# A change to a kernel

A Trainium2 kernel in Tile for eight cores. Each change is traced through the code before it is run; then its result is given, and at the end why.

## The inputs

From the reference program:

~~~python
kernel_name = 'mk_conv_seq_d2_conv_nchw96_d1e003'
~~~

The reference program's inputs, by name, type and shape, before any split over the cores:

~~~text
x: bfloat16 [16, 96, 64, 64]
L0_conv_fc1_w: bfloat16 [96, 96]
L0_conv_fc1_b: bfloat16 [96]
L0_conv_fc1_s: bfloat16 [96]
L0_conv_fc1_t: bfloat16 [96]
L0_conv_ew: bfloat16 [192, 192]
L0_conv_eb: bfloat16 [192]
L0_conv_es: bfloat16 [192]
L0_conv_et: bfloat16 [192]
L0_conv_fc2_w: bfloat16 [96, 192]
L0_conv_fc2_b: bfloat16 [96]
L0_conv_fc2_s: bfloat16 [96]
L0_conv_fc2_t: bfloat16 [96]
L1_conv_w1: bfloat16 [576, 96]
L1_conv_g1: bfloat16 [576]
L1_conv_b1: bfloat16 [576]
L1_conv_m1: bfloat16 [576]
L1_conv_v1: bfloat16 [576]
L1_conv_wd: bfloat16 [576, 1, 3, 3]
L1_conv_gd: bfloat16 [576]
L1_conv_bd: bfloat16 [576]
L1_conv_md: bfloat16 [576]
L1_conv_vd: bfloat16 [576]
L1_conv_w2: bfloat16 [96, 576]
L1_conv_g2: bfloat16 [96]
L1_conv_b2: bfloat16 [96]
L1_conv_m2: bfloat16 [96]
L1_conv_v2: bfloat16 [96]
~~~

## The kernel

This version passes the check below.

~~~python
import concourse.tile as tile
import concourse.bass as bass
from concourse import mybir
AF = mybir.ActivationFunctionType
ALU = mybir.AluOpType
F32 = mybir.dt.float32
BF = mybir.dt.bfloat16
PSUM = bass.MemoryType.PSUM
EPS = 1e-5
NG = 18
BIG = 16384.0
NY = 5
COL = 0.513
LAT = dict(pe=0.2, act=0.11, dve=0.09, pool=0.1)
BIAS = 0.4
TOL = 0.2
SWITCH = 0.11
def input_shard_spec():
    return {"x": (("core_a", "core_b", "hbm"), None, None, None)}
class Step:
    def __init__(self, ops, deps=(), key=None, slots=(), mode=None, gate=None, need=0, follow=False):
        self.ops, self.deps, self.key, self.slots, self.mode, self.gate = ops, deps, key, slots, mode, gate
        self.need = need
        self.follow = follow
class Planner:
    def __init__(self, slots):
        self.free = dict(pe=0.0, act=0.0, dve=0.0, pool=0.0)
        self.slots = {k: [0.0] * n for k, n in slots.items()}
        self.ready = {}
        self.done = set()
        self.mode = None
        self.gens = []
    def add(self, gen, name, t0, dur, steps):
        g = [gen, (t0, dur / steps), None, name, 0]
        self.gens.append(g)
        self.step(g, None)
    def step(self, g, choice):
        try:
            g[2] = g[0].send(choice)
            g[4] += 1
        except StopIteration:
            self.done.add(g[3])
            self.gens.remove(g)
    def plan(self, st):
        t = 0.0
        for d in st.deps:
            t = max(t, self.ready[d])
        for tag in set(st.slots):
            n = max(st.slots.count(tag), st.need)
            t = max(t, self.slots[tag][n - 1])
        start, ahead, free, choice = 0.0, 0.0, dict(self.free), []
        for i, (e, d) in enumerate(st.ops):
            if e == "multi":
                f, es = dict(free), []
                for _ in range(d[0]):
                    e = "act" if max(t, f["act"]) + d[1] < max(t, f["dve"]) + d[2] + BIAS else "dve"
                    f[e] = max(t, f[e]) + (d[1] if e == "act" else d[2])
                    es.append(e)
                start = max(start, min(max(t, free[e]) for e in set(es)) - ahead)
                end = max(f[e] + LAT[e] for e in set(es))
                ahead += end - t
                free, t = f, end
                choice.append(es)
                continue
            if e == "sq":
                e = "dve" if max(t, free["dve"]) + d[1] + 0.8 < max(t, free["pool"]) + d[0] else "pool"
                d = d[e == "dve"]
            elif e == "any":
                e = "act" if free["act"] < free["dve"] + BIAS else "dve"
                d = d[0] if e == "act" else d[1]
            choice.append(e)
            if e == "pe" and st.mode and st.mode.split(">")[0] != self.mode:
                d += SWITCH
            b = max(t, free[e])
            start = max(start, b - ahead)
            ahead += d + LAT[e]
            free[e] = b + d
            t = free[e] + LAT[e]
        return start, t, free, choice
    def run(self):
        last = None
        while self.gens:
            cands = []
            forced = [g for g in self.gens if g is last and g[2].follow]
            for g in forced or self.gens:
                st = g[2]
                if any(d not in self.ready for d in st.deps) or (st.gate is not None and not st.gate()):
                    continue
                start, end, free, choice = self.plan(st)
                cost = start + (SWITCH if st.mode and st.mode.split(">")[0] != self.mode else 0.0)
                cands.append((cost, start - (g[1][0] + g[4] * g[1][1]), g, end, free, choice))
            assert cands, [g[3] for g in self.gens]
            first = min(c[0] for c in cands)
            best = max((c for c in cands if c[0] <= first + TOL), key=lambda c: c[1])[1:]
            _, g, end, free, choice = best
            st, last = g[2], g
            self.free = free
            if st.mode:
                self.mode = st.mode.split(">")[-1]
            for tag in st.slots:
                self.slots[tag].pop(0)
            for tag in st.slots:
                self.slots[tag].append(end)
            if st.key:
                self.ready[st.key] = end
            self.step(g, choice)
def pe(cols):
    return ("pe", cols * COL / 1000.0)
def act(n, bias=False):
    return ("act", 0.05 + n * 0.000833 + (0.094 if bias else 0.0))
def dve(n, per=1.04):
    return ("dve", 0.065 + n * per / 1000.0)
def either(n):
    return ("any", (act(n)[1], dve(n)[1]))
def kernel(tc, ins, outs):
    nc = tc.nc
    with (
        tc.tile_pool(name="const", bufs=1) as cp,
        tc.tile_pool(name="stage", bufs=2) as wp,
        tc.tile_pool(name="l0", bufs=2) as p0,
        tc.tile_pool(name="l1", bufs=2) as p1,
        tc.tile_pool(name="land", bufs=1, space=bass.MemoryType.DRAM) as dp,
        tc.tile_pool(name="sm", bufs=2, space=PSUM) as psm,
        tc.tile_pool(name="g", bufs=3, space=PSUM) as psg,
    ):
        K = dict(dp=dp, nc=nc, tc=tc, cp=cp, wp=wp, p0=p0, p1=p1, psm=psm, psg=psg)
        E = mybir.EngineType
        with tc.manual_schedule(engines={E.PE, E.Activation, E.DVE, E.Pool}):
            build(K, ins, outs)
def build(K, ins, outs):
    nc, tc, cp, wp = K["nc"], K["tc"], K["cp"], K["wp"]
    p0, p1, psm, psg = K["p0"], K["p1"], K["psm"], K["psg"]
    dp = K["dp"]
    V, A, G, T = nc.vector, nc.scalar, nc.gpsimd, nc.tensor
    def evac(e, out, in_):
        if e == "act":
            A.activation(out, in_, AF.Copy)
        else:
            V.tensor_copy(out=out, in_=in_)
    xa = cp.tile([97, 2, 4096], BF, name="xa")
    y = cp.tile([97, NY, 512], BF, name="y")
    x1 = [cp.tile([97, 68, 66], BF, name=f"x1_{b}") for b in range(2)]
    xd = ins["x"]
    def load_x(eng, b, r0, r1):
        eng.dma_start(out=xa[0:96, b, r0 * 64:r1 * 64], in_=xd[b, :, r0:r1, :].rearrange("c h w -> c (h w)"))
    def vecs(names, n, eng, nm, per=1):
        t = wp.tile([n, len(names), per], BF, name=nm, bufs=1)
        for i, k in enumerate(names):
            eng.dma_start(out=t[:, i, :], in_=ins[k][:].rearrange("(j p) -> p j", p=n))
        return t
    w1r = wp.tile([96, 96], BF, name="w1r", bufs=1)
    nc.sync.dma_start(out=w1r[:], in_=ins["L0_conv_fc1_w"][:, :])
    v1 = vecs(["L0_conv_fc1_" + k for k in "bst"], 96, A, "v1")
    load_x(nc.sync, 0, 0, 8)
    ve = wp.tile([96, 3, 2], BF, name="ve", bufs=1)
    ew = wp.tile([96, 2, 192], BF, name="ew", bufs=1)
    nc.sync.dma_start(out=ew[:], in_=ins["L0_conv_ew"][:, :].rearrange("(j p) c -> p j c", p=96))
    load_x(nc.sync, 0, 8, 24)
    w2r = wp.tile([96, 192], BF, name="w2r", bufs=1)
    nc.sync.dma_start(out=w2r[:], in_=ins["L0_conv_fc2_w"][:, :])
    load_x(nc.sync, 0, 24, 64)
    v2 = vecs(["L0_conv_fc2_" + k for k in "bst"], 96, nc.sync, "v2")
    warm = cp.tile([1, 8], F32, name="warm")
    V.memset(warm[:], 0.0)
    A.activation(warm[:], warm[:], AF.Gelu)
    idf = cp.tile([128, 128], F32, name="idf")
    idb = cp.tile([128, 128], BF, name="idb")
    trif = wp.tile([128, 128], F32, name="trif", bufs=1)
    pexp = cp.tile([128, 18], F32, name="pexp")
    onesr = cp.tile([1, 512], BF, name="onesr")
    ones_row = lambda n: onesr[:].unsqueeze(1).to_broadcast([1, n, 512])
    G.memset(idb[:], 0.0)
    G.affine_select(out=idb[:], in_=idb[:], pattern=[[-1, 128]], base=0, channel_multiplier=1,
                    compare_op=ALU.not_equal, fill=1.0)
    for i, k in enumerate(("eb", "es", "et")):
        nc.gpsimd.dma_start(out=ve[:, i, :], in_=ins["L0_conv_" + k][:].rearrange("(j p) -> p j", p=96))
    G.memset(idf[:], 0.0)
    G.affine_select(out=idf[:], in_=idf[:], pattern=[[-1, 128]], base=0, channel_multiplier=1,
                    compare_op=ALU.not_equal, fill=1.0)
    G.memset(trif[:], 1.0)
    G.affine_select(out=trif[:], in_=trif[:], pattern=[[1, 128]], base=0, channel_multiplier=-1,
                    compare_op=ALU.is_ge, fill=0.0)
    G.memset(pexp[:], -0.5)
    G.memset(onesr[:], 1.0)
    V.memset(xa[96:97, 0, 0:1024], 1.0)
    V.memset(y[96:97, 0:2, :], 1.0)
    ones96 = cp.tile([96, 1], BF, name="ones96")
    V.memset(ones96[:], 1.0)
    mhalf = cp.tile([96, 64], BF, name="mhalf")
    V.memset(mhalf[:], -0.5)
    inv8 = [cp.tile([128, 128], BF, name=f"inv8_{i}") for i in range(3)]
    for i in range(3):
        V.memset(inv8[i][:], 0.0)
    sel = cp.tile([128, 4, 96], BF, name="sel")
    V.memset(sel[:], 0.0)
    negd = cp.tile([128, 64], BF, name="negd")
    tmpd = cp.tile([128, 64], F32, name="tmpd")
    id64 = cp.tile([128, 64], BF, name="id64")
    nat = wp.tile([96, 2, 3, 97], BF, name="enat", bufs=1)
    V.memset(nat[:, :, 0, 96:97], 0.0)
    V.tensor_add(out=tmpd[:], in0=idf[:, 0:64], in1=idf[:, 64:128])
    V.tensor_scalar(out=negd[:], in0=tmpd[:], scalar1=-BIG, scalar2=None, op0=ALU.mult)
    V.tensor_copy(out=id64[:], in_=tmpd[:])
    W1T = cp.tile([97, 96], BF, name="W1T")
    w1n = wp.tile([96, 97], BF, name="w1n", bufs=1)
    V.tensor_scalar(out=w1n[:, 0:96], in0=w1r[:], scalar1=v1[:, 1, :], scalar2=None, op0=ALU.mult)
    V.scalar_tensor_tensor(out=w1n[:, 96:97], in0=v1[:, 0, :], scalar=v1[:, 1, :], in1=v1[:, 2, :], op0=ALU.mult,
                           op1=ALU.add)
    ps = psm.tile([128, 1024], BF, name="psw", tag="sm")
    T.transpose(ps[0:97, 0:96], w1n[:], idb[0:96, 0:96])
    A.activation(W1T[:], ps[0:97, 0:96], AF.Copy)
    U = cp.tile([128, 128], BF, name="U")
    W3 = cp.tile([97, 3, 192], BF, name="W3")
    Wzu = W3[:, 0:2, :].rearrange("p a c -> p (a c)")
    Wsf = W3[:, 2, :]
    def edge():
        ews = wp.tile([96, 2, 192], F32, name="ews", bufs=1)
        for j in range(2):
            yield Step([("dve", 0.65)], deps=("ve",), key=f"ews{j}")
            V.tensor_scalar(out=ews[:, j, :], in0=ew[:, j, :], scalar1=ve[:, 1, j:j + 1], scalar2=None, op0=ALU.mult)
            V.tensor_copy(out=nat[:, j, 0, 0:96], in_=ews[:, j, 96:192])
            V.tensor_sub(out=nat[:, j, 1, 0:96], in0=ews[:, j, 0:96], in1=ews[:, j, 96:192])
            V.tensor_copy(out=nat[:, j, 2, 0:96], in_=ews[:, j, 0:96])
            yield Step([("dve", 0.2)], deps=(f"ews{j}",), key=f"nat{j}")
            V.scalar_tensor_tensor(out=nat[:, j, 1, 96:97], in0=ve[:, 0, j:j + 1], scalar=ve[:, 1, j:j + 1],
                                   in1=ve[:, 2, j:j + 1], op0=ALU.mult, op1=ALU.add)
            V.tensor_copy(out=nat[:, j, 2, 96:97], in_=nat[:, j, 1, 96:97])
        yield Step([pe(900), act(576)], deps=("nat0", "nat1"), slots=("sm",), mode="full", key="W3")
        ps = psm.tile([128, 1024], BF, name="psw", tag="sm")
        for j in range(2):
            for i in range(3):
                T.transpose(ps[0:97, 192 * i + 96 * j:192 * i + 96 * j + 96], nat[:, j, i, :], idb[0:96, 0:96])
        A.activation(W3[:].rearrange("p a c -> p (a c)"), ps[0:97, 0:576], AF.Copy)
        yield Step([("dve", 0.9)], key="sel")
        for j in range(4):
            V.tensor_scalar(out=sel[:, j, :], in0=sel[:, j, :], scalar1=idf[:, j:j + 1], scalar2=idf[:, 4 + j:5 + j],
                            op0=ALU.add, op1=ALU.add)
        yield Step([("dve", 0.3)], key="U")
        V.memset(trif[0:64, 64:128], 0.0)
        V.scalar_tensor_tensor(out=U[:], in0=idf[:], scalar=16.0, in1=trif[:], op0=ALU.mult, op1=ALU.add)
    G.dma_start(out=xa[96:97, 0, 1024:4096].rearrange("p (a c) -> p a c", c=512), in_=ones_row(6))
    G.dma_start(out=y[96:97, 2:NY, :], in_=ones_row(NY - 2))
    W2T = cp.tile([128, 3, 96], BF, name="W2T")
    f2c = cp.tile([96, 1], F32, name="f2c")
    P = Planner(dict(sm=2, g=3))
    P.ready.update(w2=3.5, l1w=11.0, ve=1.0)
    L1W = {}
    def prep():
        w1raw = wp.tile([96, 6, 96], BF, name="w1raw", bufs=1)
        nc.sync.dma_start(out=w1raw[:], in_=ins["L1_conv_w1"][:, :].rearrange("(j p) c -> p j c", p=96))
        b1v = vecs(["L1_conv_" + k for k in ("g1", "b1", "m1", "v1")], 96, nc.sync, "b1v", 6)
        dvs = wp.tile([NG, 4, 32], BF, name="dvs", bufs=1)
        for i, k in enumerate(("gd", "bd", "md", "vd")):
            nc.sync.dma_start(out=dvs[:, i, :], in_=ins["L1_conv_" + k][:].rearrange("(g c) -> g c", c=32))
        wdr = wp.tile([128, NG, 9], BF, name="wdr", bufs=1)
        for q in range(4):
            nc.sync.dma_start(out=wdr[32 * q:32 * q + 32, :, :],
                              in_=ins["L1_conv_wd"][:, :, :, :].rearrange("(g c) o kh kw -> c g (o kh kw)", c=32))
        w2raw = wp.tile([96, 576], BF, name="w2raw", bufs=1)
        nc.sync.dma_start(out=w2raw[:], in_=ins["L1_conv_w2"][:, :])
        b2v = vecs(["L1_conv_" + k for k in ("g2", "b2", "m2", "v2")], 96, nc.sync, "b2v")
        load_x(nc.sync, 1, 0, 64)
        yield Step([("dve", 0.7)], deps=("w2",))
        w2n = wp.tile([96, 3, 128], BF, name="w2n", bufs=1)
        V.memset(w2n[:, 1:3, :], 0.0)
        V.tensor_scalar(out=w2n[:, 0, :], in0=w2r[:, 0:128], scalar1=v2[:, 1, :], scalar2=None, op0=ALU.mult)
        V.tensor_scalar(out=w2n[:, 1, 0:64], in0=w2r[:, 128:192], scalar1=v2[:, 1, :], scalar2=None, op0=ALU.mult)
        V.tensor_copy(out=w2n[:, 2, 64:128], in_=w2n[:, 1, 0:64])
        V.scalar_tensor_tensor(out=f2c[:], in0=v2[:, 0, :], scalar=v2[:, 1, :], in1=v2[:, 2, :], op0=ALU.mult,
                               op1=ALU.add)
        yield Step([pe(300), ("dve", 0.3)], slots=("sm",), mode="full", key="W2T")
        ps = psm.tile([128, 1024], BF, name="psw", tag="sm")
        for i in range(3):
            T.transpose(ps[:, 96 * i:96 * i + 96], w2n[:, i, :], idb[0:96, 0:96])
        V.tensor_copy(out=W2T[:].rearrange("p a c -> p (a c)"), in_=ps[:, 0:288])
        for b in range(2):
            yield Step([("pool", 0.4)])
            G.memset(x1[b][:, 0, :], 0.0)
            G.memset(x1[b][:, 65:68, :], 0.0)
            yield Step([("pool", 1.1)])
            G.memset(x1[b][:, 1:65, 0:1], 0.0)
            G.memset(x1[b][:, 1:65, 65:66], 0.0)
            G.dma_start(out=x1[b][96:97, 1:65, 1:65], in_=onesr[:, 0:64].unsqueeze(1).to_broadcast([1, 64, 64]))
        yield Step([("pool", 1.1)], key="ones1")
        G.dma_start(out=xa[96:97, 1, :].rearrange("p (a c) -> p a c", c=512), in_=ones_row(8))
        def rs(dst, g_t, v_t, np_, nf, key):
            vf = wp.tile([128, 18], F32, name="vf")
            V.tensor_scalar(out=vf[0:np_, 0:nf], in0=v_t, scalar1=EPS, scalar2=None, op0=ALU.add)
            yield Step([("pool", 0.3 + 0.175 * nf)], deps=(key + "a",), key=key + "b")
            G.tensor_tensor(out=vf[0:np_, 0:nf], in0=vf[0:np_, 0:nf], in1=pexp[0:np_, 0:nf], op=ALU.pow)
            yield Step([("dve", 1.0)], deps=(key + "b",), key=key)
            V.tensor_mul(out=dst, in0=vf[0:np_, 0:nf], in1=g_t)
        yield Step([("dve", 0.1)], deps=("l1w",), key="rsaa")
        E1T = cp.tile([97, 576], BF, name="E1T")
        s1 = wp.tile([96, 6], F32, name="s1", bufs=1)
        yield from rs(s1[:], b1v[:, 0, :], b1v[:, 3, :], 96, 6, "rsa")
        n1 = wp.tile([96, 6, 97], BF, name="n1", bufs=1)
        t1 = wp.tile([96, 6], F32, name="t1", bufs=1)
        G.tensor_tensor(out=n1[:, :, 0:96], in0=w1raw[:], in1=s1[:].unsqueeze(2).to_broadcast([96, 6, 96]), op=ALU.mult)
        V.tensor_mul(out=t1[:], in0=b1v[:, 2, :], in1=s1[:])
        V.tensor_sub(out=n1[:, :, 96:97], in0=b1v[:, 1, :].unsqueeze(2), in1=t1[:].unsqueeze(2))
        yield Step([("pool", 1.3)], key="n1")
        c = (yield Step([pe(600), either(576)], deps=("n1",), slots=("sm",), mode="full"))[1]
        ps = psm.tile([128, 1024], BF, name="psw", tag="sm")
        for j in range(6):
            T.transpose(ps[0:97, 96 * j:96 * j + 96], n1[:, j, :], idb[0:96, 0:96])
        evac(c, E1T[:], ps[0:97, 0:576])
        yield Step([("pool", 0.95)], key="dvq")
        dvq = wp.tile([NG, 4, 4, 32], BF, name="dvq", bufs=1)
        for q in range(4):
            G.tensor_copy(out=dvq[:, :, q, :], in_=dvs[:])
        yield Step([pe(512), ("dve", 0.15)], deps=("dvq",), slots=("sm",), mode="full")
        dvp = wp.tile([128, 4, NG], F32, name="dvp", bufs=1)
        ps = psm.tile([128, 1024], BF, name="psw", tag="sm")
        for i in range(4):
            T.transpose(ps[:, 18 * i:18 * i + 18], dvq[:, i, :, :].rearrange("g q c -> g (q c)"), idb[0:NG, 0:NG])
        V.tensor_copy(out=dvp[:].rearrange("p a g -> p (a g)"), in_=ps[:, 0:72])
        yield Step([("dve", 0.1)], key="rsba")
        sd = wp.tile([128, NG], F32, name="sd", bufs=1)
        yield from rs(sd[:], dvp[:, 0, :], dvp[:, 3, :], 128, NG, "rsb")
        td = cp.tile([128, NG], F32, name="td")
        tdm = wp.tile([128, NG], F32, name="tdm", bufs=1)
        V.tensor_mul(out=tdm[:], in0=dvp[:, 2, :], in1=sd[:])
        for t in range(2):
            for hh in range(2):
                r = slice(64 * hh, 64 * hh + 64)
                V.tensor_sub(out=td[r, t ^ hh::2], in0=dvp[r, 1, t::2], in1=tdm[r, t::2])
        wds = wp.tile([128, NG, 9], F32, name="wds", bufs=1)
        G.tensor_tensor(out=wds[:], in0=wdr[:], in1=sd[:].unsqueeze(2).to_broadcast([128, NG, 9]), op=ALU.mult)
        yield Step([("pool", 0.3)])
        cf = wp.tile([128, NG, 16], BF, name="cf", bufs=1)
        G.memset(cf[:], 0.0)
        for iy in range(2):
            for ix in range(2):
                r = slice(32 * (2 * iy + ix), 32 * (2 * iy + ix) + 32)
                yield Step([("pool", 1.1)])
                cv = cf[r].rearrange("p (g t) (da db oy ox) -> p g t da db oy ox", t=2, da=2, db=2, oy=2)
                wv = wds[r].rearrange("p (g t) (ky kx) -> p g t ky kx", t=2, ky=3)
                for t in range(2):
                    jy = iy ^ t
                    for (da, oy, ky) in ((slice(0, 2), jy, slice(0, 3, 2)),
                                         (slice(1 - jy, 2 - jy), 1 - jy, slice(1, 2))):
                        for (db, ox, kx) in ((slice(0, 2), ix, slice(0, 3, 2)),
                                             (slice(1 - ix, 2 - ix), 1 - ix, slice(1, 2))):
                            G.tensor_copy(out=cv[:, :, t, da, db, oy, ox], in_=wv[:, :, t, ky, kx])
        yield Step([("dve", 0.8)])
        m32 = wp.tile([128, 32], BF, name="m32", bufs=1)
        V.tensor_add(out=m32[:], in0=tmpd[:, 0:32], in1=tmpd[:, 32:64])
        cf2 = wp.tile([128, NG, 16, 2], BF, name="cf2", bufs=1)
        V.tensor_copy(out=cf2[:], in_=cf[:].unsqueeze(3).to_broadcast([128, NG, 16, 2]))
        m32p = m32[:].rearrange("p (c t) -> p c t", t=2).unsqueeze(1).to_broadcast([128, 16, 16, 2])
        DW = cp.tile([128, NG, 16, 32], BF, name="DW")
        L1W.update(E1T=E1T, DW=DW, td=td)
        for g in range(NG):
            (c,) = yield Step([("sq", (1.0, 0.35))], key=f"DW{g}")
            (V if c == "dve" else G).tensor_tensor(
                out=DW[:, g, :, :].rearrange("p o (c t) -> p o c t", t=2),
                in0=cf2[:, g, :, :].unsqueeze(2).to_broadcast([128, 16, 16, 2]), in1=m32p, op=ALU.mult)
        yield Step([("dve", 0.1)], key="rsca")
        s2 = wp.tile([96, 1], F32, name="s2", bufs=1)
        yield from rs(s2[:], b2v[:, 0, :], b2v[:, 3, :], 96, 1, "rsc")
        t2 = cp.tile([96, 1], F32, name="t2")
        V.tensor_mul(out=t2[:], in0=b2v[:, 2, :], in1=s2[:])
        V.tensor_sub(out=t2[:], in0=b2v[:, 1, :], in1=t2[:])
        pn = wp.tile([96, NG, 4, 32], BF, name="pn", bufs=1)
        for q in range(4):
            yield Step([("dve", 0.25)], key="pn")
            V.tensor_scalar(out=pn[:, :, q, :], in0=w2raw[:].rearrange("o (g c) -> o g c", c=32),
                            scalar1=s2[:], scalar2=None, op0=ALU.mult)
        P2T = cp.tile([128, NG, 96], BF, name="P2T")
        for g0 in range(0, NG, 6):
            c = (yield Step([pe(600), either(576)], deps=("pn",), slots=("sm",), mode="full", key="P2T"))[1]
            ps = psm.tile([128, 1024], BF, name="psw", tag="sm")
            for j in range(6):
                T.transpose(ps[:, 96 * j:96 * j + 96], pn[:, g0 + j, :, :].rearrange("o q c -> o (q c)"),
                            idb[0:96, 0:96])
            evac(c, P2T[:, g0:g0 + 6, :].rearrange("p g c -> p (g c)"), ps[:, 0:576])
        L1W.update(P2T=P2T, t2=t2)
    ST = {}
    def front(s):
        b, r0 = divmod(s, 8)
        k = lambda n: f"{n}{s}"
        xs = xa[:, b, r0 * 512:(r0 + 1) * 512]
        (c,) = (yield Step([pe(512), either(512)], slots=("sm",), mode="full", key=k("y"),
                           gate=lambda: s < 3 or f"front{s - 3}" in P.done))[1:]
        ps = psm.tile([128, 512], F32, name="psy", tag="sm")
        T.matmul(ps[0:96, :], W1T[:], xs, start=True, stop=True)
        evac(c, y[0:96, s % NY, :].rearrange("p (w r c) -> p r w c", w=8, r=8),
             ps[0:96, :].rearrange("p (r w c) -> p r w c", w=8, r=8))
        (c,) = yield Step([("sq", (1.12, 0.34))], deps=(k("y"),), key=k("ysq"))
        ysq = p0.tile([96, 512], BF, name="ysq", bufs=3)
        (V if c == "dve" else G).tensor_tensor(out=ysq[:], in0=y[0:96, s % NY, :], in1=y[0:96, s % NY, :], op=ALU.mult)
        zu = p0.tile([128, 4, 384], BF, name="zu", bufs=4)
        def zpart(j, c):
            ps = psm.tile([128, 512], F32, name="pszu", tag="sm")
            T.matmul(ps[:, 0:384], y[:, s % NY, 128 * j:128 * j + 128], Wzu, start=True, stop=True)
            evac(c, zu[:, j, :], ps[:, 0:384])
        def zstep(j):
            return Step([pe(384), either(384)], deps=(k("y"), "W3"), slots=("sm",), mode="full", key=k(f"zu{j}"),
                        gate=None if j else (lambda: s < 4 or f"back{s - 4}" in P.done))
        zpart(0, (yield zstep(0))[1])
        zpart(1, (yield zstep(1))[1])
        yield Step([pe(40), dve(4), ("pool", 1.4)], deps=(k("ysq"),), slots=("sm",), mode="full", key=k("inv"))
        pc = psm.tile([128, 512], F32, name="pss", tag="sm")
        for i in range(4):
            T.matmul(pc[:, i:i + 1], ysq[:, 128 * i:128 * i + 128], ones96[:], start=True, stop=True)
        ssc = p0.tile([128, 4], F32, name="ssc", bufs=3)
        V.tensor_scalar(out=ssc[:], in0=pc[:, 0:4], scalar1=1e-24, scalar2=None, op0=ALU.max)
        inv = p0.tile([128, 4], F32, name="inv", bufs=3)
        G.tensor_tensor(out=inv[:], in0=ssc[:], in1=pexp[:, 0:4], op=ALU.pow)
        i8 = inv8[s % 3]
        G.tensor_copy(out=i8[:, 0:4], in_=inv[:])
        G.tensor_tensor(out=i8[:, 4:8], in0=inv[:], in1=i8[:, 0:4], op=ALU.subtract)
        zpart(2, (yield zstep(2))[1])
        zpart(3, (yield zstep(3))[1])
        yield Step([pe(128), dve(128)], deps=(k("inv"),), slots=("sm",), mode="full", key=k("it"))
        pi = psm.tile([128, 1024], BF, name="psi", tag="sm")
        T.transpose(pi[:, 0:128], i8[:], idb[:])
        it = p0.tile([128, 128], BF, name="it", bufs=3)
        V.tensor_copy(out=it[:], in_=pi[:, 0:128])
        yield Step([pe(512), dve(512)], deps=(k("it"), "sel"), slots=("sm",), mode="full", key=k("xn"))
        pb = psm.tile([128, 512], F32, name="psb", tag="sm")
        for j in range(4):
            T.matmul(pb[0:96, 128 * j:128 * j + 128], sel[:, j, :], it[:], start=True, stop=True)
        xn = p0.tile([96, 512], BF, name="xn", bufs=3)
        V.tensor_tensor(out=xn[:], in0=pb[0:96, :], in1=y[0:96, s % NY, :], op=ALU.mult)
        (c,) = yield Step([("sq", (1.12, 0.34))], deps=(k("xn"),), key=k("xq"))
        xq = p0.tile([96, 512], BF, name="xq", bufs=3)
        (V if c == "dve" else G).tensor_tensor(out=xq[:], in0=xn[:], in1=xn[:], op=ALU.mult)
        yield Step([pe(768), ("dve", 1.07)], deps=(k("xq"),), slots=("sm",), mode="c64", key=k("rep"))
        ps = psm.tile([128, 512], F32, name="psr", tag="sm")
        for h in range(2):
            T.matmul(ps[64 * h:64 * h + 64, 0:256], idb[:, 0:64], negd[:].unsqueeze(1).to_broadcast([128, 4, 64]),
                     start=True, stop=False, skip_group_check=True)
        for q in range(2):
            for p in range(2):
                for h in range(2):
                    w = 4 * q + 2 * h + p
                    T.matmul(ps[64 * h:64 * h + 64, (2 * q + p) * 64:(2 * q + p) * 64 + 64],
                             xn[:, 64 * w:64 * w + 64], xn[:, 64 * w:64 * w + 64], start=False, stop=False,
                             skip_group_check=True)
        for h in range(2):
            T.matmul(ps[64 * h:64 * h + 64, 0:256], mhalf[:],
                     xq[:].rearrange("k (q h pi) -> k q h pi", q=2, h=2)[:, :, h, :], start=False, stop=True,
                     skip_group_check=True)
        rep = p0.tile([128, 256], BF, name="rep", bufs=3)
        m8 = p0.tile([128, 4, 8], F32, name="m8", bufs=3)
        for j in range(4):
            V.max(out=m8[:, j, :], in_=ps[:, 64 * j:64 * j + 64])
        for j in range(4):
            V.match_replace(out=rep[:, 64 * j:64 * j + 64], in_to_replace=m8[:, j, :],
                            in_values=ps[:, 64 * j:64 * j + 64], imm_value=BIG)
        yield Step([pe(256), dve(256)], deps=(k("rep"),), slots=("sm",), mode="full", key=k("mt"))
        pt = psm.tile([128, 1024], BF, name="pst2", tag="sm")
        for q in range(2):
            T.transpose(pt[:, 128 * q:128 * q + 128], rep[:, 128 * q:128 * q + 128], idb[:])
        mt = p0.tile([128, 256], BF, name="mt", bufs=3)
        V.tensor_scalar(out=mt[:], in0=pt[:, 0:256], scalar1=BIG / 2, scalar2=None, op0=ALU.is_ge)
        (c,) = (yield Step([pe(256), either(256)], deps=(k("mt"), "U"), slots=("sm",), mode="full", key=k("rk")))[1:]
        ps = psm.tile([128, 512], F32, name="psk", tag="sm")
        T.matmul(ps[:, 0:256], U[:], mt[:], start=True, stop=True)
        rk = p0.tile([128, 256], BF, name="rk", bufs=3)
        evac(c, rk[:], ps[:, 0:256])
        yield Step([("dve", 1.05)], deps=(k("rk"),), key=k("S"), gate=lambda: s < 2 or f"back{s - 2}" in P.done)
        S = p0.tile([128, 4, 8, 64], BF, name="S", bufs=2)
        for kk in range(8):
            V.tensor_scalar(out=S[:, :, kk, :], in0=rk[:].rearrange("j (b i) -> j b i", b=4),
                            scalar1=float(17 + kk), scalar2=None, op0=ALU.is_equal)
        ST[s] = (zu, S)
    idk = id64[:].unsqueeze(1).to_broadcast([128, 8, 64])
    def back(s):
        k = lambda n: f"{n}{s}"
        ys = y[:, s % NY, :]
        first = lambda: f"front{s}" in P.done and (s < 1 or f"back{s - 1}" in P.done) and (
            s < 2 or f"tail{s - 2}" in P.done)
        started = False
        for q in range(2):
            for h in range(2):
                qh = 2 * q + h
                yield Step([pe(1024), act(1024)], deps=(k("S"), k(f"zu{qh}")), slots=("g",), mode="r64",
                           key=k(f"gl{qh}"), gate=None if started else first, need=0 if h else 2, follow=h == 1)
                if not started:
                    started = True
                    zu, S = ST[s]
                    gl = p0.tile([128, 12, 512], BF, name="gl", bufs=2)
                    sl = p0.tile([128, 12, 64], BF, name="sl", bufs=2)
                    ST[s] = (gl, sl)
                ps = psg.tile([128, 2, 512], F32, name="pg", tag="g")
                for p in range(2):
                    r = slice(64 * p, 64 * p + 64)
                    T.matmul(ps[:, p, :], zu[r, qh, 0:128], S[r, qh, :, :], start=True, stop=False)
                for p in range(2):
                    r = slice(64 * p, 64 * p + 64)
                    T.matmul(ps[:, p, :], zu[r, qh, 192:320], idk[r], start=False, stop=True)
                A.activation(gl[:, 4 * q + 2 * h:4 * q + 2 * h + 2, :], ps[:], AF.Gelu)
        for q in range(2):
            yield Step([pe(1024), act(1024)], slots=("g",), mode="r64c64", key=k(f"gl{4 + q}"), need=0 if q else 2,
                       follow=q == 1)
            ps = psg.tile([128, 2, 512], F32, name="pg", tag="g")
            for (c0, one_hot, st) in ((128, True, True), (320, False, False)):
                for h in range(2):
                    for p in range(2):
                        r = slice(64 * p, 64 * p + 64)
                        T.matmul(ps[64 * h:64 * h + 64, p, :], zu[r, 2 * q + h, c0:c0 + 64],
                                 S[r, 2 * q + h, :, :] if one_hot else idk[r], start=st, stop=not st)
            A.activation(gl[:, 8 + 2 * q:10 + 2 * q, :], ps[:], AF.Gelu)
        yield Step([pe(768), act(768)], slots=("g",), mode="c64", key=k("sl"))
        ps = psg.tile([128, 2, 512], F32, name="pg", tag="g")
        for h in range(2):
            T.matmul(ps[64 * h:64 * h + 64, 0, :], Wsf[:, 64 * h:64 * h + 64], ys, start=True, stop=True)
        for h in range(2):
            T.matmul(ps[64 * h:64 * h + 64, 1, 0:256], Wsf[:, 128:192],
                     ys.rearrange("k (q h pi) -> k q h pi", q=2, h=2)[:, :, h, :], start=True, stop=True)
        A.activation(sl[:].rearrange("p a i -> p (a i)"), ps[:].rearrange("p a i -> p (a i)")[:, 0:768], AF.Gelu)
    def tail(s):
        b, r0 = divmod(s, 8)
        k = lambda n: f"{n}{s}"
        gate = lambda: f"back{s}" in P.done and (s < 1 or f"tail{s - 1}" in P.done)
        hm = None
        for i, (b0, b1) in enumerate(((0, 4), (4, 8), (8, 12))):
            for n in (256, 128, 64):
                dk = {0: (k("gl0"), k("gl1")), 4: (k("gl2"), k("gl3")), 8: (k("gl4"), k("gl5"))}[b0]
                yield Step([dve(4 * n, 0.52)], deps=dk + ("W2T",), gate=gate)
                if hm is None:
                    gl, sl = ST.pop(s)
                    hm = p0.tile([128, 12, 64], BF, name="hm")
                V.tensor_tensor(out=gl[:, b0:b1, 0:n], in0=gl[:, b0:b1, 0:n], in1=gl[:, b0:b1, n:2 * n], op=ALU.max)
        yield Step([dve(768, 0.52)], deps=(k("sl"),), key=k("hm"))
        V.tensor_tensor(out=hm[:], in0=gl[:, :, 0:64], in1=sl[:], op=ALU.max)
        hf = hm[:].rearrange("p a i -> p (a i)")
        yield Step([pe(1024), dve(512)], deps=(k("hm"),), slots=("sm",), mode="full", key=k("x1_"))
        ps = psm.tile([128, 512], F32, name="psf", tag="sm")
        o = ps[0:96, :].rearrange("o (r wc) -> o r wc", r=8)
        T.matmul(o, W2T[:, 0, :], hf[:, 0:512].rearrange("k (w r c) -> k r w c", w=8, r=8), start=True, stop=False,
                 skip_group_check=True)
        for q in range(2):
            for h in range(2):
                c0 = 8 * (4 * q + 2 * h)
                T.matmul(o[:, :, c0:c0 + 16], W2T[:, 1 + h, :],
                         hf[:, 512 + 128 * q:640 + 128 * q].rearrange("k (p r c) -> k r p c", p=2, r=8),
                         start=False, stop=(q == 1 and h == 1), skip_group_check=True)
        V.scalar_tensor_tensor(
            out=x1[b][0:96, 1 + 8 * r0:9 + 8 * r0, 1:65], in0=o, scalar=f2c[:],
            in1=xa[0:96, b, r0 * 512:(r0 + 1) * 512].rearrange("p (r wc) -> p r wc", r=8),
            op0=ALU.add, op1=ALU.add)
    def unit(u):
        b, a0 = u // 4, 8 * (u % 4)
        last = 8 * b + min(7, 2 * (u % 4) + 2)
        x1b = x1[b]
        na, n, ne = 8, 256, 9
        k = lambda x: f"U{u}{x}"
        gate = lambda: f"tail{last}" in P.done and "prep" in P.done and (u < 1 or f"unit{u - 1}" in started_units)
        h2 = {}
        h1s = {}
        W = {}
        def estep(j):
            return Step([pe(2 * 297), act(594)], deps=(f"x1_{last}",), slots=("g",), mode="c32", key=k(f"h1{j}"),
                        gate=gate, need=0 if j % 2 or j == NP - 1 else 2, follow=j % 2 == 1)
        def expand(j):
            h1 = h1s[j] = p1.tile([128, 2, 9, 33], BF, name="h1", bufs=6)
            ps = psg.tile([128, 2, 512], F32, name="pg", tag="g")
            r = 2 * a0
            for t in range(2):
                g = 2 * j + t
                for iy in range(2):
                    for ix in range(2):
                        q = 2 * (iy ^ t) + ix
                        T.matmul(ps[32 * q:32 * q + 32, t, 0:297], W["E1T"][:, 32 * g:32 * g + 32],
                                 x1b[:, r + iy:r + iy + 2 * ne - 1:2, ix:ix + 65:2], start=True, stop=True)
            A.activation(h1[:].rearrange("p t a b -> p t (a b)"), ps[:, :, 0:297], AF.Relu)
        def dstep(js):
            n = 2 * len(js)
            return Step([pe(n * 3 * 256 + 200), ("multi", (n, act(256, True)[1], dve(256)[1]))],
                        deps=tuple(k(f"h1{j}") for j in js), slots=("g",), mode="c64>r64c64", key=k("h2"))
        def depthwise(js, cs):
            h1p = []
            def mm(i, j, h1, t, oy, da, db, r, start, stop):
                x = 4 * (2 * da + db) + 2 * oy
                T.matmul(pd[64 * oy:64 * oy + 64, t ^ oy, i, :],
                         W["DW"][r, 2 * j + t, x:x + 2, :].rearrange("p o c -> p (o c)"),
                         h1[r, t, da:da + na, db:db + 32], start=start, stop=stop,
                         skip_group_check=True)
            pd = psg.tile([128, 2, 2, 256], F32, name="pg", tag="g")
            for i, j in enumerate(js):
                h1 = h1s.pop(j)
                h1p.append(h1)
                for m in range(2):
                    for t in range(2):
                        for oy in range(2):
                            mm(i, j, h1, t, oy, oy, m, slice(0, 128), i == 0 and m == 0, False)
            for i, j in enumerate(js):
                for m in range(2):
                    for rh in range(2):
                        for oy in range(2):
                            mm(i, j, h1p[i], rh ^ oy, oy, 1 - oy, m, slice(64 * rh, 64 * rh + 64), False, m == 1)
            for i, j in enumerate(js):
                for h in range(2):
                    g = 2 * j + h
                    h2[g] = p1.tile([128, 256], BF, name=f"h2_{g}", bufs=2)
                    if cs[2 * i + h] == "act":
                        A.activation(h2[g][:], pd[:, h, i, :], AF.Relu, bias=W["td"][:, g:g + 1])
                    else:
                        V.tensor_scalar(out=h2[g][:], in0=pd[:, h, i, :], scalar1=W["td"][:, g:g + 1], scalar2=0.0,
                                        op0=ALU.add, op1=ALU.max)
        NP = NG // 2
        yield estep(0)
        W.update(L1W)
        expand(0)
        yield estep(1)
        expand(1)
        for j in range(0, NP, 2):
            for i in (j + 2, j + 3):
                if i < NP:
                    yield estep(i)
                    expand(i)
            js = [i for i in (j, j + 1) if i < NP]
            depthwise(js, (yield dstep(js))[1])
        started_units.add(f"unit{u}")
        osb = p1.tile([96, 16, 64], BF, name="osb", bufs=2)
        land = []
        parts = 2 if u == 7 else 1
        ma = na // parts
        m = 32 * ma
        for part in range(parts):
            yield Step([pe(18 * m), ("dve", 4 * dve(m)[1])], deps=(k("h2"),), slots=("g", "g"), mode="r32")
            pr = [psg.tile([128, 2, 512], F32, name="pg", tag="g") for _ in range(2)]
            for g in range(NG):
                for q in range(4):
                    r = slice(32 * q, 32 * q + 32)
                    T.matmul(pr[q // 2][0:96, q % 2, 0:m], W["P2T"][r, g ^ (q // 2), :], h2[g][r, m * part:m * part + m],
                             start=(g == 0), stop=(g == NG - 1), tile_position=(32 * q, 0))
            o0, i0 = 2 * ma * part, 1 + 2 * a0 + 2 * ma * part
            for oy in range(2):
                for ox in range(2):
                    V.scalar_tensor_tensor(
                        out=osb[:, o0 + oy:o0 + 2 * ma:2, ox:64:2],
                        in0=pr[oy][0:96, ox, 0:m].rearrange("p (a b) -> p a b", a=ma), scalar=W["t2"][:],
                        in1=x1b[0:96, i0 + oy:i0 + 2 * ma:2, 1 + ox:65:2], op0=ALU.add, op1=ALU.add)
            emit_out(b, 2 * a0 + o0, 2 * ma, osb[:, o0:o0 + 2 * ma, :], land, part)
    started_units = set()
    def emit_out(b, r, nr, osb, land, part):
        if not land:
            land.append(p1.tile([96, 16 // nr, 8, nr * 64], BF, name="land", bufs=1))
        lf = land[0][:, part, :, :]
        with tc.collective(replica_groups=[list(range(8))], shared_outs=[lf], sems=1) as cc:
            inc = cc.remote_dma_broadcast_einops(lf, osb.rearrange("p a b -> p (a b)"),
                                                 remote_sem=cc.sems[0], repeat="R p f -> S p R f")
            cc.wait_inc(cc.sems[0], inc, acquire=[lf])
        nc.sync.dma_start(
            out=outs[0][:, :, r:r + nr, :].rearrange("(k two) c h w -> two c k (h w)", two=2)[b], in_=lf)
    F = [8.0 + 2 * min(s, 1) + 7.5 * max(0, min(s, 5) - 1) + 14.0 * max(0, s - 5) for s in range(19)]
    P.add(edge(), "edge", -9.0, 3.0, 7)
    P.add(prep(), "prep", 4.0, 34.0, 50)
    for s in range(16):
        P.add(front(s), f"front{s}", F[s], 10.0, 14)
        P.add(back(s), f"back{s}", F[s] + 11.0, F[s + 2] - F[s + 1], 7)
        P.add(tail(s), f"tail{s}", F[s + 2] + 2.0, 8.0, 11)
    for u in range(8):
        t0 = F[(2, 4, 6, 7)[u % 4] + 8 * (u // 4) + 2] + 10.0
        P.add(unit(u), f"unit{u}", t0, 28.0, 15)
    P.run()
~~~

## The check

Each version is built for the chip and then run in the instruction-level simulator with its race detector on. The run must end, and the outputs must be finite and agree with the reference within bounds. A version can fail by a data race, a semaphore race, a deadlock, NaN or inf, wrong values, a read of memory that it has not written, or a refusal by the build. The simulator fills memory that was never written with NaN and refuses most reads of bytes that still belong to an earlier tile. Tile gives a tile its slot at its first write; tiles of one tag take their slots in the order in which the code first writes them, while other ready work may be reordered; a deadlock over slots is found when the kernel is built. The race detector takes semaphore waits and drains, with what follows from them, as order. Queue order serves between TensorE's matmuls and transposes, except in the row-tile case below; on another engine it does not order a compute instruction's write after an earlier compute instruction's read, whatever the distance. It also counts as data races, when nothing orders them, two engines on one PSUM bank and 32-partition quadrant, reads included; two matmuls from different row tiles of one tiling mode into one bank and quadrant; and two Pool instructions in which different Q7 cores both read or both write the same 16 partitions, the cores being counted from each operand's start partition. A wait on an engine's compute instruction covers its earlier compute instructions. Most reads of SBUF or PSUM bytes last written under another tensor's name are refused, padding included.

## Change 1, to the kernel above

~~~diff
--- before.py
+++ after.py
@@ -461,8 +461,8 @@
         T.matmul(ps[:, 0:256], U[:], mt[:], start=True, stop=True)
         rk = p0.tile([128, 256], BF, name="rk", bufs=3)
         evac(c, rk[:], ps[:, 0:256])
-        yield Step([("dve", 1.05)], deps=(k("rk"),), key=k("S"), gate=lambda: s < 2 or f"back{s - 2}" in P.done)
-        S = p0.tile([128, 4, 8, 64], BF, name="S", bufs=2)
+        yield Step([("dve", 1.05)], deps=(k("rk"),), key=k("S"), gate=lambda: s < 3 or f"back{s - 3}" in P.done)
+        S = p0.tile([128, 4, 8, 64], BF, name="S", bufs=3)
         for kk in range(8):
             V.tensor_scalar(out=S[:, :, kk, :], in0=rk[:].rearrange("j (b i) -> j b i", b=4),
                             scalar1=float(17 + kk), scalar2=None, op0=ALU.is_equal)
@@ -472,7 +472,7 @@
         k = lambda n: f"{n}{s}"
         ys = y[:, s % NY, :]
         first = lambda: f"front{s}" in P.done and (s < 1 or f"back{s - 1}" in P.done) and (
-            s < 2 or f"tail{s - 2}" in P.done)
+            s < 3 or f"tail{s - 3}" in P.done)
         started = False
         for q in range(2):
             for h in range(2):
@@ -482,8 +482,8 @@
                 if not started:
                     started = True
                     zu, S = ST[s]
-                    gl = p0.tile([128, 12, 512], BF, name="gl", bufs=2)
-                    sl = p0.tile([128, 12, 64], BF, name="sl", bufs=2)
+                    gl = p0.tile([128, 12, 512], BF, name="gl", bufs=3)
+                    sl = p0.tile([128, 12, 64], BF, name="sl", bufs=3)
                     ST[s] = (gl, sl)
                 ps = psg.tile([128, 2, 512], F32, name="pg", tag="g")
                 for p in range(2):
@@ -515,14 +515,14 @@
     def tail(s):
         b, r0 = divmod(s, 8)
         k = lambda n: f"{n}{s}"
-        gate = lambda: f"back{s}" in P.done and (s < 1 or f"tail{s - 1}" in P.done)
+        gate = lambda: s < 1 or f"tail{s - 1}" in P.done
         hm = None
         for i, (b0, b1) in enumerate(((0, 4), (4, 8), (8, 12))):
             for n in (256, 128, 64):
                 dk = {0: (k("gl0"), k("gl1")), 4: (k("gl2"), k("gl3")), 8: (k("gl4"), k("gl5"))}[b0]
                 yield Step([dve(4 * n, 0.52)], deps=dk + ("W2T",), gate=gate)
                 if hm is None:
-                    gl, sl = ST.pop(s)
+                    gl, sl = ST[s]
                     hm = p0.tile([128, 12, 64], BF, name="hm")
                 V.tensor_tensor(out=gl[:, b0:b1, 0:n], in0=gl[:, b0:b1, 0:n], in1=gl[:, b0:b1, n:2 * n], op=ALU.max)
         yield Step([dve(768, 0.52)], deps=(k("sl"),), key=k("hm"))
@@ -549,7 +549,7 @@
         x1b = x1[b]
         na, n, ne = 8, 256, 9
         k = lambda x: f"U{u}{x}"
-        gate = lambda: f"tail{last}" in P.done and "prep" in P.done and (u < 1 or f"unit{u - 1}" in started_units)
+        gate = lambda: f"tail{last}" in P.done and "prep" in P.done and (u < 2 or f"unit{u - 2}" in P.done) and (u < 1 or f"unit{u - 1}" in started_units)
         h2 = {}
         h1s = {}
         W = {}
@@ -557,7 +557,7 @@
             return Step([pe(2 * 297), act(594)], deps=(f"x1_{last}",), slots=("g",), mode="c32", key=k(f"h1{j}"),
                         gate=gate, need=0 if j % 2 or j == NP - 1 else 2, follow=j % 2 == 1)
         def expand(j):
-            h1 = h1s[j] = p1.tile([128, 2, 9, 33], BF, name="h1", bufs=6)
+            h1 = h1s[j] = p1.tile([128, 2, 9, 33], BF, name=f"h1_{u % 2}", bufs=4)
             ps = psg.tile([128, 2, 512], F32, name="pg", tag="g")
             r = 2 * a0
             for t in range(2):
@@ -604,6 +604,7 @@
                                         op0=ALU.add, op1=ALU.max)
         NP = NG // 2
         yield estep(0)
+        started_units.add(f"unit{u}")
         W.update(L1W)
         expand(0)
         yield estep(1)
@@ -615,7 +616,6 @@
                     expand(i)
             js = [i for i in (j, j + 1) if i < NP]
             depthwise(js, (yield dstep(js))[1])
-        started_units.add(f"unit{u}")
         osb = p1.tile([96, 16, 64], BF, name="osb", bufs=2)
         land = []
         parts = 2 if u == 7 else 1
~~~

### Trace

1. The diff in order.
   - Front: the `S` gate moves from `back{s - 2}` to `back{s - 3}`, and `S` goes from 2 to 3 buffers.
   - Back: the `first` gate moves from `tail{s - 2}` to `tail{s - 3}`. `gl` and `sl` go from 2 to 3 buffers.
   - Tail: the gate drops `back{s}`, and `ST.pop(s)` becomes `ST[s]`.
   - Unit: the gate gains `unit{u - 2}` in `P.done`. `h1` becomes two tags, `h1_0` and `h1_1`, of 4 buffers each. `started_units.add` moves from after the last `depthwise` to just after `estep(0)`.
   - No semaphore, PSUM tag or shape changes.

2. `ST[s]` in the early tail. Could it still hold `(zu, S)`? The tail's first step has `deps=dk`, with `k("gl0")` and `k("gl1")`. `ready["gl0"]` is set when that step is chosen, and the generator then runs `ST[s] = (gl, sl)` in the same `send`. So the tail unpacks `(gl, sl)`. Back holds its own locals. This closes.

3. The tail's in-place max beside an unfinished back. Blocks 0:4, 4:8 and 8:12 depend on gl0/gl1, gl2/gl3 and gl4/gl5 respectively. Each Gelu writes two planes of one block, so every plane is emitted before its reader. `sl` is covered by `deps=(k("sl"),)`. Tile orders ScalarE's write before VectorE's read. This closes.

4. Slots of `gl`, `sl` and `S`. Back s first writes `gl`; with 3 slots it takes the one of s-3, and `tail{s - 3}` in `P.done` means its last reader is emitted. `S` for s reuses the slot of s-3, whose readers are in back s-3, required done. `hm` keeps two slots, and the tails stay serial through `tail{s - 1}`. No slot cycle appears.

5. The `h1` tags. For u=0 the order is expand 0, 1, then 2, 3, then `depthwise([0, 1])`, which makes 4 live tiles; then 4, 5 are expanded with 2, 3 live, again 4. The last trip has j=8 alone. Four slots hold one unit. Units u and u-2 share a tag, and u-2 must be in `P.done`. This closes.

6. Overlap of units. `h2_{g}` has two buffers; units u and u-1 occupy both, and u-2 is finished by the new gate. `osb` also has two. `land` has one, and each `emit_out` is emitted whole. Each `pg` allocation and its last use lie within one step, so no `g` slot is held open across a yield. All eight cores run the same program. This closes.

7. The `y` ring, `y[0:96, s % NY, :]` with `NY = 5`. Front s overwrites the columns of s-5, and back s-5 reads them in its `sl` step. The only gate on the write is `front{s - 3}` in `P.done`. Formerly front s-3 could finish only after `back{s - 5}`, through the `S` gate, which closed the reuse exactly. Now front s-3 needs only `back{s - 6}`. For s=8: front 5 can finish after back 2, and front 8 may then write column 3 while back 3 has not emitted its `ys` matmul. The `zu` gate does not help: it comes after the y write, and front 7's gate on back 3 is not required by front 8. If the planner picks that order, back 3 reads front 8's `y`. The code order itself is then wrong, so Tile would preserve the wrong order and `sl` would be finite but wrong. Whether it is picked depends on planner costs; back s-5 is far more overdue, so this stays possible rather than certain.

8. SBUF growth: `S` adds 4096 bytes per partition, `gl` 12288, `sl` 1536, and `h1` two more tiles of 1188 bytes, padded to 1216. The total growth is 20352 bytes. That is large, so the whole is added in bytes, rows rounded to 32.

9. Pool `cp`: xa 16384, y 5120, x1 17952, DW 18432, P2T 3456, E1T 1152, W3 1152, onesr 1024, inv8 768, sel 768, W2T 576, idf 512, then idb, tmpd and U 768, W1T 192, mhalf, negd and id64 384, and warm, pexp, ones96, f2c, td and t2 320. The sum is 68960.

10. Pool `wp`: pn 4608, ews 1536, nat 1184, n1 1184, w1raw 1152, w2raw 1152, cf2 1152, dvq 1024, ew 768, w2n 768, wds 672, cf 576, trif 512, w2r 384, wdr 352, dvp 288, dvs 256, w1n 224, w1r 192, vf 192, and the small ones 544. The sum is 18720.

11. Pool `p0`: gl 3 × 12288 = 36864, S 12288, zu 4 × 3072 = 12288, sl 4608, ysq, xn and xq 9216, hm 3072, rep, mt and rk 4608, it 768, m8 384, ssc and inv 192. The sum is 84288.

12. Pool `p1`: `h1_0` and `h1_1` 8 × 1216 = 9728, h2 18 × 2 × 512 = 18432, osb 4096, land 8 × 1024 × 2 = 16384. The sum is 48640.

13. The four pools are opened in one `with` and live together: 68960 + 18720 + 84288 + 48640 = 220608 bytes. The Trainium skill's SBUF page gives 224 KiB active per partition and about 208 KiB usable after the 16 KiB DMA-descriptor scratch, which is 212992. The new total exceeds this by 7616. The old total, 220608 - 20352 = 200256, fits, in agreement with the passing version. Rounding accounts for only a few hundred bytes, too little to change the result. Would the scratch be absent? The kernel issues `G.dma_start`, which is the descriptor path that uses it.

14. Weighing. The space overrun holds on every schedule and is met when pools are placed, before anything runs. The `y` reuse of step 7 depends on the planner and would show only as wrong values later. The remaining places close. The forecast is a refusal by the build for lack of SBUF space, with wrong values as the second choice.

Verdict before the run: the build refuses it (chance of passing: 13 in 100).

### Result

The version was refused by the build.

~~~text
ValueError: Not enough space for pool "l1" with 47.5 kb per partition, max_allocated=0 in MemoryType.SB. There was 39.875 kb per partition left
Pool allocated at kernel.py:121
~~~

## Trying a fix

Step 13 found this: pool "l1" asks for step 12's 48640 bytes, 47.5 kb, against 39.875 kb left, so 7.625 kb are missing. One `gl` buffer is 12 kb; its gate returns to `tail{s - 2}`. Step 7's `y` reuse gains a gate on `back{s - NY}`.

~~~diff
--- before.py
+++ after.py
@@ -383,5 +383,6 @@
         xs = xa[:, b, r0 * 512:(r0 + 1) * 512]
         (c,) = (yield Step([pe(512), either(512)], slots=("sm",), mode="full", key=k("y"),
-                           gate=lambda: s < 3 or f"front{s - 3}" in P.done))[1:]
+                           gate=lambda: (s < 3 or f"front{s - 3}" in P.done) and (
+                               s < NY or f"back{s - NY}" in P.done)))[1:]
         ps = psm.tile([128, 512], F32, name="psy", tag="sm")
         T.matmul(ps[0:96, :], W1T[:], xs, start=True, stop=True)
@@ -473,5 +474,5 @@
         ys = y[:, s % NY, :]
         first = lambda: f"front{s}" in P.done and (s < 1 or f"back{s - 1}" in P.done) and (
-            s < 3 or f"tail{s - 3}" in P.done)
+            s < 2 or f"tail{s - 2}" in P.done)
         started = False
         for q in range(2):
@@ -483,5 +484,5 @@
                     started = True
                     zu, S = ST[s]
-                    gl = p0.tile([128, 12, 512], BF, name="gl", bufs=3)
+                    gl = p0.tile([128, 12, 512], BF, name="gl", bufs=2)
                     sl = p0.tile([128, 12, 64], BF, name="sl", bufs=3)
                     ST[s] = (gl, sl)
~~~

With two `gl` buffers 51.875 kb remain for the 47.5 kb of "l1", a margin of 4.375 kb. The third `S` buffer, the early tail and the unit overlap stay. `back{s - NY}` never depends on front s, so the new gate closes no cycle. The remaining risk is the new interleaving of units: an overtaking unit could disturb the `land` slot, though the older unit's due times make that unlikely. Chance of passing: 83 in 100.

The patched version passed the check.

The run confirms that two `gl` buffers leave room; the patched version was not run on a chip. It cures the overrun and gives up the third `gl` buffer and the looser `tail{s - 3}` gate of `back`. With `tail{s - 2}` back, the third `sl` buffer is more than the gates need. The `y` gate, not tested alone, restores the old wait of front s for back s-5. `land`, held by unit 7 across a `yield`, still rests on the planner not placing unit 6's `emit_out` between unit 7's two.

## Why change 1 failed

The deciding rule is room per partition: every SBUF pool open at the same time takes its tags' padded bytes times their buffers, and `l1`, placed last, gets what the others leave. It comes from the message; the Trainium skill's SBUF page, with about 208 KiB usable on trn2, agrees closely. Before the change two buffers each of `S`, `gl` and `sl` and six of `h1` kept the sum inside it.

On a chip. The build refuses this version, so no program exists and nothing reaches a chip.

The trace in hindsight. The forecast was right, and steps 8 to 13 decided it, apart from the figures corrected below.

Step 9, "x1 17952": each row of 8976 rounds to 8992, so 17984, and the `cp` sum is 68992. The old and new totals of step 13 rise by the same 32.

Step 13, "exceeds this by 7616": the message gives 7808. The `x1` rounding explains 32 of the 192; the printed code does not account for 160.

Step 6, "each `emit_out` is emitted whole", does not close `land`: for `u == 7` one tile with `bufs=1` serves two calls with a `yield` between.

Step 7 stands as a possible second fault, not run by itself. The kernel before the change lacks it: the `back{s - 2}` gate makes front s wait, through front s-3, for back s-5. The patched version puts that wait on the `y` write itself, so its pass does not show whether the planner would have picked the wrong order.

To carry over. When a change deepens several SBUF tags at once, multiply each tile's padded bytes by its added buffers and compare the sum over all open pools with the room per partition. When a gate is loosened, also check rings indexed by hand, such as `s % NY`, that relied on it.
